# A change to a kernel

A Trainium2 kernel in raw Bass. Each change is traced through the code before it is run; then its result is given, and at the end why.

## The inputs

From the reference program:

~~~python
kernel_name = 'mk_recurrent_d2_jaxref_r8_cf61c7'
~~~

The reference program's inputs, by name, type and shape:

~~~text
L0_attn_x: float32 [1, 1024, 512]
L0_attn_Wqk_w: float32 [128, 512]
L0_attn_Wqk_b: float32 [128]
L0_attn_Wv_w: float32 [64, 512]
L0_attn_Wv_b: float32 [64]
L0_attn_Wo_w: float32 [512, 64]
L0_attn_Wo_b: float32 [512]
L0_ffn_W_base: float32 [512, 512]
L0_ffn_b_base: float32 [512]
L0_ffn_W_router: float32 [8, 512]
L0_ffn_A: float32 [8, 16, 512]
L0_ffn_B: float32 [8, 512, 16]
L1_attn_Wq: float32 [4096, 512]
L1_attn_Wk: float32 [1024, 512]
L1_attn_Wv: float32 [1024, 512]
L1_attn_Wo: float32 [512, 4096]
L1_attn_q_norm_w: float32 [128]
L1_attn_k_norm_w: float32 [128]
L1_ffn_w_up_codes: int32 [704512]
L1_ffn_w_up_absmax: float32 [11008]
L1_ffn_b_up: float32 [1376]
L1_ffn_w_up_lora_a: float32 [512, 16]
L1_ffn_w_up_lora_b: float32 [16, 1376]
L1_ffn_w_down_codes: int32 [704512]
L1_ffn_w_down_absmax: float32 [11008]
L1_ffn_b_down: float32 [512]
L1_ffn_w_down_lora_a: float32 [1376, 16]
L1_ffn_w_down_lora_b: float32 [16, 512]
~~~

## The kernel

This version passes the check below. Parts that the changes do not touch are left out, as marked.

~~~python
import math
import numpy as np
import concourse.bass as bass
from concourse import mybir
from contextlib import ExitStack
F32 = mybir.dt.float32
F32R = mybir.dt.float32r
I32 = mybir.dt.int32
ALU = mybir.AluOpType
ACT = mybir.ActivationFunctionType
AX = mybir.AxisListType
P = 128
TOK, D = 1024, 512
NT, KT = TOK // P, D // P
H0, E0 = 8, 8
NEXP, RANK0 = 8, 16
HKV, GRP, HD = 8, 4, 128
FF, RANK1 = 1376, 16
FT = -(-FF // P)
LN_EPS, RMS_EPS = 1e-5, 1e-6
WQK_H, WQK_L = 0, 2048
WBASE_H, WBASE_L = 4096, 6144
NVAR = 256
WVAR_H, WVAR_L = 8192, 9216
WEXP_H, WEXP_L = 10240, 10752
WO0_H, WO0_L = 11264, 11776
QS, KS = 12288, 14336
VPAD_AT = (0, 1024, 2048, 3072, 8192, 9216, 4096, 5120)
W_H, W_L = 0, 5120
WOUT = KT * 768
QT = 10240
KTR = 12288
VN = 14336
PT = 16384
OT = 19456
ARENA = 21504
FW = (0, 5120, 2048)
LA_H, LA_L = 7168, 7680
X2 = 8192
LB_H, LB_L = 10240, 11648
DLA_H, DLA_L = 13056, 14464
DLB_H, DLB_L = 15872, 16384
XLA = 16896
ZT = 17920
C_ID = 0
C_TRI = C_ID + P
C_MASK = C_TRI + NEXP * NEXP
C_BQK = C_MASK + 4
C_QKW = C_BQK + 4
C_BUP = C_QKW + 2
C_SLOPE = C_BUP + FT
C_ISL = C_SLOPE + HKV * GRP
C_EXP = C_ISL + HKV * 5
C_BD = C_EXP + 9
NCONST = C_BD + D
R_BV, R_BO, R_BB = 0, 64, 64 + D
NROWS = 64 + 2 * D
# ... lines 58 to 61 left out
LINES = [(NF4[2 * k + 1] - NF4[2 * k], NF4[2 * k] - 2 * k * (NF4[2 * k + 1] - NF4[2 * k])) for k in range(8)]
DQN = 704
NDQ = FT * 1024 // DQN
RAWC = 768
def _cut(src, hi, lo, n, step):
    return [(src + a, hi + a, lo + a, min(step, n - a)) for a in range(0, n, step)]
# ... lines 68 to 73 left out
QFF = QL1 + 8 * HKV
FF_CHUNKS = ([(True, 0, LA_H, LA_L, 512, P)]
# ... lines 76 to 79 left out
FF_LA, FF_W, FF_LB, FF_DLA, FF_DLB = 1, (3, 5), 7, 9, 10
FF_EARLY = 7
NFFC = len(FF_CHUNKS)
SCORE_AT = {0: 0, 1: 1, 3: 2, 5: 3}
EXP_AT = {1: 0, 2: 1, 4: 2, 6: 3}
STEPS = NT * HKV
def slot_items(n):
    i = n % NT
    nk = i + 1
    group = {a: [kb for kb in range(nk) if 3 - (nk - 1 - kb) * 4 // nk == a] for a in range(4)}
    s1, s2 = n + 1 < STEPS, n + 2 < STEPS
    seq = []
    def put(*names, when=True):
        if when:
            seq.extend(names)
    put("V")
    put(("CH", 4), when=n > 0 and i == 1)
    for a in range(4):
        if a == 3:
            put("WO", when=n > 0 and i != 1)
        put(("S", a), when=s1)
        if a == 0:
            put("PQ", "PKV", when=s2)
        if a > 0:
            put(("NR", a - 1), when=s1)
        put(*[("T", kb) for kb in group[a]])
        put(("EX", a), when=s1)
        put(("CH", a + 5), when=n > 0 and i == 1 and a < 3)
        put(("CH", a), when=n < STEPS - NT and i == 5)
        if n >= STEPS - 2:
            put(("FC", a + 4 * (i - 6)), when=a + 4 * (i - 6) < FF_EARLY)
        if a == (1 if nk > 4 else 2):
            put("QN", when=s2)
        if a == 1:
            put("DA")
    put("QK", when=s2)
    put("WO", when=n > 0 and i == 1)
    put(("NR", 3), when=s1)
    put("E", "DB")
    return seq
T_LN0, T_QK, T_VAR, T_HW, T_ATT = 0, 8, 16, 24, 32
T_LN1 = T_ATT + 2 * H0 * NT
T_PRO = T_LN1 + NT
T_BASE = T_PRO + 6
S_ATT, S_PRO = NT, NT + 2 * H0 * 4
S_BASE = S_PRO + 4
W_PRO = NT
W_BASE = W_PRO + 2
PV_BASE = 2 * H0 * NT
OT_BASE = 2
EX_PRO = 2 * H0 * 4
EX_BASE = EX_PRO + 4
P_PER, V_PER = 56, 3
def _tables():
    t, s, w, pv = T_BASE, S_BASE, W_BASE, PV_BASE
    at = {}
    for n in range(STEPS):
        for x in slot_items(n):
            if x in ("PKV",) or x[0] == "T":
                at[n, x] = t
                t += 1
            elif x == "QK":
                at[n, "QT"], at[n, "KT"] = t, t + 1
                t += 2
            elif x[0] == "S":
                at[n, x] = s
                s += 1
            elif x in ("PQ", "WO"):
                at[n, x] = w
                w += 1
        at[n, "last"] = t - 1
        for kb in range(n % NT + 1):
            at[n, ("PV", kb)] = pv
            pv += 1
    at[STEPS, "WO"] = w
    return at, t, s, w + 1, pv
AT, T_END, S_END, W_END, PV_END = _tables()
def w1_place(c):
    return (c * 768, 768) if c < 4 else (WOUT + (c - 4) * 512, 512)
def at(g, i, name):
    if isinstance(g, int):
        return AT[8 * g + i, name]
    return g * (AT[8 + i, name] - AT[i, name]) + AT[i, name]
def hold(eng, sem, value, passed):
    eng.wait_ge(sem, value)
    if not isinstance(value, int):
        eng.sem_inc(passed, 1)
class Tally:
    def __init__(self, eng, sem, passed):
        self.eng, self.sem, self.passed, self.base, self.n = eng, sem, passed, 0, 0
    def done(self, ins):
        ins.then_inc(self.sem, 1)
        self.n += 1
    def settle(self):
        hold(self.eng, self.sem, self.base + self.n, self.passed)
    def link(self, ins):
        self.done(ins)
        self.settle()
def slots(eng, tallies, slot):
    slot(0, 0)
    start = [t.n for t in tallies]
    probe = []
    with eng.Fori(0, HKV - 1) as g:
        for t in tallies:
            t.n = 0
            t.base = t.per * g + start[tallies.index(t)]
        for i in range(1, NT + 1):
            slot(g, i)
        for t in tallies:
            assert t.n == t.per, (t.n, t.per)
            probe.append(t.n)
    for t, s in zip(tallies, start):
        t.base, t.n = 0, s + (HKV - 1) * t.per
    for i in range(1, NT):
        slot(HKV - 1, i)
def program(nc, x, w0, w1, codes, absmax, lora, consts, rows, rel, out):
    with ExitStack() as ctx:
        def sb(name, shape, dt=F32):
            return ctx.enter_context(nc.sbuf_tensor(name, shape, dt))
        def sem(name):
            return ctx.enter_context(nc.semaphore(name))
        x1_dram = nc.dram_tensor("x1_scratch", (TOK, D), F32, kind="Internal").ap()
        wd_dram = nc.dram_tensor("dequantised", (P, FT * 1024), F32, kind="Internal").ap()
        XT = sb("XT", [P, 2, KT, TOK], F32R)
        R = sb("R", [P, ARENA], F32R)
        G = sb("G", [P, NT * D])
        PB = sb("PB", [P, 2, 4, TOK])
        REL = sb("REL", [P, TOK])
        RAW = sb("RAW", [P, 2, RAWC])
        QN = sb("QN", [P, 5 * HD])
        VS = sb("VS", [P, 4, HD])
        DQ = sb("DQ", [P, 4, DQN])
        C = sb("C", [P, NCONST])
        JUNK = sb("JUNK", [P, 10, HD], mybir.dt.bfloat16)
        NM = sb("NM", [P, 8])
        SM = sb("SM", [P, 8])
        RI = sb("RI", [P, 8])
        SQ = sb("SQ", [P, 2, 5])
        SQB = sb("SQB", [P, 2, 5])
        SQC = sb("SQC", [P, 2, 5])
        INV = sb("INV", [P, 2, 5])
        SLC = sb("SLC", [P, 4])
        QKW = sb("QKW", [P, 2])
        ST = sb("ST", [P, 2, 6])
        MV = sb("MV", [P, 2, 2])
        VE = sb("VE", [P, 2])
        RSTD = sb("RSTD", [P, 2])
        CMP = sb("CMP", [P, 2, 512])
        RT = sb("RT", [P, 8, 64])
        LA = DQ[:, :, :].rearrange("p a n -> p (a n)")
        HN = LA[:, 0:1024]
        VN0 = LA[:, 1024:1536]
        ROWS = LA[:, 1536:1536 + NROWS]
        PBF = PB[:, :, :, :].rearrange("p a b n -> p (a b n)")
        XS = [PBF[:, t * D:(t + 1) * D] for t in range(4)]
        XN = [PBF[:, (4 + t) * D:(5 + t) * D] for t in range(4)]
        TMP = [PBF[:, (8 + t) * D:(9 + t) * D] for t in range(6)]
        CODES = DQ[:, 0, :].bitcast(I32)
        Y_AT = (6, 7, 14, 15)
        IDENT = C[:, C_ID:C_ID + P]
        S = [ctx.enter_context(nc.psum_tensor(f"S{k}", [P, 1024], F32)) for k in range(2)]
        T = [ctx.enter_context(nc.psum_tensor(f"T{k}", [P, 512], F32)) for k in range(2)]
        VB = ctx.enter_context(nc.psum_tensor("VB", [P, 512], F32))
        WB = ctx.enter_context(nc.psum_tensor("WB", [P, 512], F32))
# ... lines 244 to 254 left out
        t_full = sem("t_full")
        t_act = sem("t_act")
        t_free = sem("t_free")
        s_full = sem("s_full")
        s_free = sem("s_free")
        w_full = sem("w_full")
        w_free = sem("w_free")
# ... lines 262 to 301 left out
        p_passed = sem("p_passed")
        block = ctx.enter_context(nc.Block())
        def y_bank(t):
            return S[t // 2 % 2][:, t % 2 * 512:(t % 2 + 1) * 512]
        def r(off, n, p=P):
            return R[0:p, off:off + n]
        def rf(off, n, p=P):
            return R[0:p, off:off + n].bitcast(F32)
# ... lines 310 to 314 left out
            def raw(q, src, rows_=P):
                if q >= 2:
                    sp.wait_ge(split, q - 1)
                n = src.shape[-1]
                sp.dma_start(RAW[0:rows_, q % 2, 0:n], src).then_inc(in_raw[q % 2], 16)
# ... lines 320 to 333 left out
            def w1_chunk(g, c):
                q = QL1 + c
                a, n = w1_place(c)
                if isinstance(g, int):
                    raw(q + 8 * g, w1[g * P:(g + 1) * P, a:a + n])
                else:
                    sp.wait_ge(split, g * 8 + q - 1)
                    sp.dma_start(RAW[:, q % 2, 0:n], w1[bass.ds(g * P, P), a:a + n]).then_inc(in_raw[q % 2], 16)
# ... lines 342 to 355 left out
            def ff_chunk(q):
                lowrank, src, _, _, n, np_ = FF_CHUNKS[q]
                raw(QFF + q, (lora if lowrank else wd_dram)[0:np_, src:src + n], np_)
            def load_codes(g, i):
                if isinstance(g, int):
                    cc = (8 * g + i) // 4
                    if cc:
                        sp.wait_ge(dq_selected, cc)
                    else:
                        sp.wait_ge(xn_ready, 2 * NT)
                        sp.wait_ge(t_free, T_LN1 + NT)
                    sp.dma_start(CODES, codes[cc * P:(cc + 1) * P, :]).then_inc(in_codes, 16)
                else:
                    sp.wait_ge(dq_selected, g * 2 + i // 4)
                    sp.dma_start(CODES, codes[bass.ds(g * (2 * P) + i // 4 * P, P), :]).then_inc(in_codes, 16)
            def slot(g, i):
                jj = i % 4
                if jj == 0:
                    load_codes(g, i)
                if i == 1:
                    w1_chunk(g, 6)
                    w1_chunk(g, 7)
                if not (isinstance(g, int) and g == HKV - 1):
                    if i == 2:
                        w1_chunk(g + 1, 0)
                        w1_chunk(g + 1, 1)
                    if i == 5:
                        w1_chunk(g + 1, 2)
                        w1_chunk(g + 1, 3)
                    if i == 6:
                        w1_chunk(g + 1, 4)
                        w1_chunk(g + 1, 5)
                elif i >= 5:
                    if i == 5:
                        sp.wait_ge(out_dq, 16 * (2 * 1024 // DQN + 2))
                    for q in {5: (0, 1), 6: (2, 3, 4), 7: (5, 6)}[i]:
                        ff_chunk(q)
                if jj == 0 and not (isinstance(g, int) and 8 * g + i == 0):
                    sp.wait_ge(dq_scaled, g * 2 + (i // 4 + 1))
                    sp.dma_start(wd_dram[:, bass.ds(g * (2 * DQN) + (i // 4 - 1) * DQN, DQN)], DQ[:, 1, :])\
                        .then_inc(out_dq, 16)
                if jj == 3:
                    sp.wait_ge(dq_selected, g * 2 + i // 4 + 1)
                    sp.dma_start(DQ[:, 3, :], absmax[bass.ds(g * (2 * P) + i // 4 * P, P), :]).then_inc(in_absmax, 16)
# ... lines 400 to 427 left out
        def _(pool):
# ... lines 429 to 431 left out
            def low_half(q, hi, lo, n, np_=P):
                hold(pool, w_high, q + 1, p_passed)
                e.tensor_tensor(r(lo, n, np_), RAW[0:np_, q % 2, 0:n], rf(hi, n, np_), ALU.subtract).then_inc(split, 1)
            def rstd(t):
                k = t % 2
                hold(pool, var_ready, t + 1, p_passed)
                ch.link(e.tensor_scalar(VE[:, k:k + 1], MV[:, k, 1:2], 1.0, LN_EPS, ALU.mult, ALU.add))
                e.tensor_tensor(RSTD[:, k:k + 1], VE[:, k:k + 1], C[:, C_EXP:C_EXP + 1], ALU.pow).then_inc(rstd_ready, 1)
            def divide(m, a, L, count, scale):
                k = m % 2 * 4 + a
                hold(pool, exp_done, count, p_passed)
                ch.link(e.tensor_tensor(RI[:, k:k + 1], SM[:, k:k + 1], C[:, C_EXP + 5:C_EXP + 6], ALU.pow))
                e.tensor_scalar(PB[:, m % 2, a, 0:L], PB[:, m % 2, a, 0:L], RI[:, k:k + 1], scale,
                                ALU.mult, ALU.mult).then_inc(probs_ready, 1)
            def inverse_rms(g, m, count):
                k = m % 2
                hold(pool, squares, count, p_passed)
                ch.link(e.tensor_scalar(SQB[:, k, :], SQ[:, k, :], 1.0 / HD, RMS_EPS, ALU.mult, ALU.add))
                ch.link(e.tensor_tensor(SQC[:, k, :], SQB[:, k, :], C[:, C_EXP:C_EXP + 5], ALU.pow))
                e.tensor_tensor(INV[:, k, :], SQC[:, k, :], C[:, bass.ds(g * 5 + C_ISL, 5)], ALU.mult)\
                    .then_inc(inv_ready, 1)
# ... lines 453 to 462 left out
            def pad_values(b, nb):
                whole = r(VPAD_AT[b], nb * 1024).rearrange("p (b n) -> p b n", b=nb)
                for h in range(H0):
                    o = h * P + 2 * E0 * h
                    hi_ap, lo_ap = whole[:, :, o:o + E0], whole[:, :, o + E0:o + 2 * E0]
                    ch.link(e.tensor_copy(hi_ap, src[:, b:b + nb, h, :]))
                    e.tensor_tensor(lo_ap, src[:, b:b + nb, h, :], hi_ap.bitcast(F32), ALU.subtract)\
                        .then_inc(vpad_ready, 1)
# ... lines 471 to 484 left out
            def w1_low(c):
                off, n = w1_place(c)
                low_half(QL1 + c, W_H + off, W_L + off, n)
            for t in range(NT + 1):
                if t < NT:
                    hold(pool, tmp_ready, t + 1, p_passed)
                    hold(pool, in_x[t % 4], 16 * (t // 4 + 3), p_passed)
                    e.tensor_tensor(XS[t % 4], XS[t % 4], TMP[t % 4], ALU.add).then_inc(x1_ready, 1)
                if t:
                    rstd(NT + t - 1)
# ... lines 495 to 502 left out
            def slot(g, i):
                n0 = g * 8 + i
                known = 8 * g + i if isinstance(g, int) else i
                L = (i + 1) % NT * P + P
                for it in slot_items(known if isinstance(g, int) else i):
                    if it == "V":
                        b = i % NT
                        if i < 2:
                            hold(pool, t_act, T_PRO + 3 * i + 1, p_passed)
                        if i >= 2:
                            hold(pool, t_act, at(g, i - 2, "PKV") + 1, p_passed)
                        elif i == 1:
                            hold(pool, t_act, g * 60 + (AT[NT - 1, "PKV"] - 60 + 1), p_passed)
                        if i == NT:
                            hold(pool, pv_done, at(g, NT - 1, ("PV", 0)) + 1, p_passed)
                        elif i:
                            hold(pool, pv_done, g * 36 + (AT[NT - 1, ("PV", b)] - 36 + 1), p_passed)
                        k = i % 4
                        ch.link(e.tensor_copy(r(VN + b * P, P), VS[:, k, :]))
                        e.tensor_tensor(r(VN + TOK + b * P, P), VS[:, k, :], rf(VN + b * P, P), ALU.subtract)\
                            .then_inc(v_split, 1)
                    elif it[0] == "NR":
                        a = it[1]
                        divide(i + 1, a, L, n0 * 4 + (EX_BASE + a + 1), 1.0)
                    elif it == "PKV":
                        inverse_rms(g + (i + 2) // 8, i + 2, n0 * 5 + 15)
            slots(pool, [ch], slot)
            hold(pool, w_full, W_END, p_passed)
            for q in range(FF_EARLY, NFFC):
                _, _, hi, lo, n, np_ = FF_CHUNKS[q]
                low_half(QFF + q, hi, lo, n, np_)
            for u in range(2, 2 * FT):
                hold(pool, fw_high, u - 1, p_passed)
                k = FW[u % 3]
# ... lines 537 to 539 left out
        def _(act):
            e = nc.scalar
            act.wait_ge(in_const, 16)
            def high_xt(k, t):
                act.wait_ge(t_full, k + 1)
                e.activation(XT[:, 0, :, t * P:(t + 1) * P], T[k % 2][:, :].rearrange("p (k n) -> p k n", k=KT),
                             ACT.Copy).then_inc(t_act, 1)
            def high_half(q, hi, n, np_=P, count=None):
                act.wait_ge(in_raw[q % 2], 16 * (q // 2 + 1) if count is None else count)
                e.activation(r(hi, n, np_), RAW[0:np_, q % 2, 0:n], ACT.Copy).then_inc(w_high, 1)
            for t in range(NT):
# ... lines 551 to 554 left out
            for u in range(8):
# ... lines 556 to 558 left out
                if u >= 2:
                    act.wait_ge(t_free, k - 1)
                e.activation(TMP[u % 2], T[k % 2][:, :], ACT.Identity, bias=C[:, C_BQK + blk:C_BQK + blk + 1])\
                    .then_inc(t_act, 1)
            for t in range(NT):
                k = T_VAR + t
                act.wait_ge(t_full, k + 1)
                e.activation(HN[:, t * P:(t + 1) * P], T[k % 2][:, 64:192], ACT.Copy).then_inc(t_act, 1)
            act.wait_ge(row_ready, 1)
            e.activation(RT[:, 2, :], RT[:, 1, :], ACT.Exp).then_inc(row_exp, 1)
            for t in range(NT):
                k = T_HW + t
                act.wait_ge(t_full, k + 1)
                if t >= 2:
                    act.wait_ge(s_full, t - 1)
                e.activation(r(OT + t % 2 * 256, P), T[k % 2][:, 0:P], ACT.Copy).then_inc(t_act, 1)
                if t >= 1:
                    act.wait_ge(y_ready, t)
# ... lines 577 to 583 left out
            def high_pt(k, c):
                act.wait_ge(t_full, k + 1)
                if isinstance(c, int) and c < 3:
                    pass
                else:
                    act.wait_ge(pv_done, c - 2)
                return T[k % 2]
            def exp0(n, a):
                u = n * 4 + a
                act.wait_ge(max_ready, u + 1)
                if n >= 2 and a == 0:
                    act.wait_ge(t_full, T_ATT + (n - 1) * NT)
                if u == 4:
                    act.wait_ge(gate_done, NT)
                k = n % 2 * 4 + a
                e.activation(PB[:, n % 2, a, :], S[u % 2][:, :], ACT.Exp, bias=NM[:, k:k + 1],
                             accum_out=SM[:, k:k + 1]).then_inc(exp_done, 1)
            for a in range(4):
                exp0(0, a)
            for n in range(2 * H0):
                for kb in range(NT):
# ... lines 605 to 607 left out
                    if c >= 3:
                        act.wait_ge(pv_done, c - 2)
                    e.activation(r(PT + c % 3 * 1024, 512), T[k % 2][:, :], ACT.Copy).then_inc(t_act, 1)
                    if kb in EXP_AT and n + 1 < 2 * H0:
                        exp0(n + 1, EXP_AT[kb])
# ... lines 613 to 622 left out
            def sum_squares(m, wcount, k):
                act.wait_ge(w_full, wcount)
                for a in range(4):
                    e.activation(JUNK[:, m % 2 * 5 + a, :], WB[:, a * HD:(a + 1) * HD], ACT.Square,
                                 accum_out=SQ[:, m % 2, a:a + 1]).then_inc(squares, 1)
                return k
            def squares_k(m, tcount, tk):
                act.wait_ge(t_full, tcount)
                e.activation(JUNK[:, m % 2 * 5 + 4, :], tk[:, 0:HD], ACT.Square, accum_out=SQ[:, m % 2, 4:5]).then_inc(squares, 1)
                e.activation(VS[:, m % 4, :], tk[:, HD:2 * HD], ACT.Copy).then_inc(t_act, 1)
            def high_qk(m, tq, tk, bq, bk):
                act.wait_ge(t_full, tq)
                e.activation(r(QT + m % 2 * 1024, 512), bq[:, :], ACT.Copy, scale=QKW[:, 0:1]).then_inc(t_act, 1)
                act.wait_ge(t_full, tk)
                e.activation(r(KTR + m % NT * P, P), bk[:, 0:P], ACT.Copy, scale=QKW[:, 1:2]).then_inc(t_act, 1)
            def exp1(m, a, L, count):
                act.wait_ge(s_free, count)
                k = m % 2 * 4 + a
                e.activation(PB[:, m % 2, a, 0:L], PB[:, m % 2, a, 0:L], ACT.Exp, scale=-1.0, bias=NM[:, k:k + 1],
                             accum_out=SM[:, k:k + 1]).then_inc(exp_done, 1)
# ... lines 643 to 664 left out
            def slot(g, i):
                known = 8 * g + i if isinstance(g, int) else i
                n0 = g * 8 + i
                L = (i + 1) % NT * P + P
                for it in slot_items(known):
                    if it[0] == "T":
                        kb = it[1]
                        c = at(g, i, ("PV", kb))
                        act.wait_ge(t_full, at(g, i, it) + 1)
                        act.wait_ge(pv_done, c - 2)
                        e.activation(r(PT + AT[i, ("PV", kb)] % 3 * 1024, 512), T[AT[known, it] % 2][:, :],
                                     ACT.Copy).then_inc(t_act, 1)
                    elif it[0] == "EX":
                        exp1(i + 1, it[1], L, at(g, i, ("S", it[1])) + (1 - S_PRO))
                    elif it == "PQ":
                        sum_squares(i + 2, at(g, i, "PQ") + 1, None)
                    elif it == "PKV":
                        squares_k(i + 2, at(g, i, "PKV") + 1, T[AT[known, "PKV"] % 2])
                    elif it == "QK":
                        high_qk(i + 2, at(g, i, "QT") + 1, at(g, i, "KT") + 1,
                                T[AT[known, "QT"] % 2], T[AT[known, "KT"] % 2])
                    elif it == "E":
                        act.wait_ge(pv_done, at(g, i, ("PV", i % NT)) + 1)
                        e.activation(r(OT + i % 2 * 1024, 512), VB[:, :], ACT.Copy).then_inc(ot_high, 1)
                    elif it[0] == "CH":
                        c = it[1]
                        if c == 0:
                            act.wait_ge(t_full, at(g, i, "PKV") + 1)
                        if c == 4:
                            act.wait_ge(w_full, at(g, i, "PQ"))
                        q = QL1 + c
                        high_half(q, W_H + w1_place(c)[0], w1_place(c)[1],
                                  count=(g + (c < 4)) * 64 + 16 * (q // 2 + 1))
                    elif it[0] == "FC":
                        _, _, hi, _, n, np_ = FF_CHUNKS[it[1]]
                        high_half(QFF + it[1], hi, n, np_)
                    elif it == "DA":
                        lines(g, i, 0)
                    elif it == "DB":
                        lines(g, i, 1)
            slots(act, [], slot)
            def high_xla(tg):
                k = T_END + tg * (FT + 1)
                act.wait_ge(t_full, k + 1)
                e.activation(r(XLA, 512, RANK1), T[k % 2][0:RANK1, :], ACT.Copy).then_inc(t_act, 1)
            def high_fw(u):
                act.wait_ge(in_fw[u % 2], 16 * (u // 2))
                if u >= 3:
                    act.wait_ge(x2_ready, u - 2)
                e.activation(r(FW[u % 3], 1024), PBF[:, u % 2 * 1024:(u % 2 + 1) * 1024], ACT.Copy).then_inc(fw_high, 1)
            high_xla(0)
            act.wait_ge(w_full, W_END)
            for q in range(FF_EARLY, NFFC):
                _, _, hi, _, n, np_ = FF_CHUNKS[q]
                high_half(QFF + q, hi, n, np_)
            for tg in range(2):
                k = T_END + tg * (FT + 1)
                for j in range(FT):
# ... lines 723 to 725 left out
                    if u >= 2:
                        act.wait_ge(t_free, T_END + (u - 2) // FT * (FT + 1) + (u - 2) % FT + 2)
                    e.activation(PBF[:, 2048 + u % 2 * 512:2560 + u % 2 * 512], T[kk % 2][:, :], ACT.Relu,
                                 bias=C[:, C_BUP + j:C_BUP + j + 1]).then_inc(t_act, 1)
                    if u + 2 < 2 * FT:
                        high_fw(u + 2)
# ... lines 732 to 740 left out
        def _(dve):
# ... lines 742 to 744 left out
            def stats(t, src):
                k = t % 2
                ch.link(e.bn_stats(ST[:, k, :], src))
                e.bn_aggr(MV[:, k, :], ST[:, k, :]).then_inc(var_ready, 1)
            def apply(t, src, slot_):
                k = t % 2
                dve.wait_ge(var_ready, t + 1)
                dve.wait_ge(rstd_ready, t + 1)
                e.tensor_scalar(XN[slot_], src, MV[:, k, 0:1], RSTD[:, k:k + 1], ALU.subtract, ALU.mult)\
                    .then_inc(xn_ready, 1)
            def low_xt(k, t):
                dve.wait_ge(t_act, k + 1)
                e.tensor_tensor(XT[:, 1, :, t * P:(t + 1) * P], T[k % 2][:, :].rearrange("p (k n) -> p k n", k=KT),
                                XT[:, 0, :, t * P:(t + 1) * P].bitcast(F32), ALU.subtract).then_inc(t_free, 1)
            dve.wait_ge(in_const, 16)
            ch.done(e.tensor_scalar(QKW[:, 0:1], C[:, C_QKW:C_QKW + 1], 1.0 / math.sqrt(HD), None, ALU.mult))
# ... lines 761 to 775 left out
            for u in range(8):
                blk, nt = u // 2, u % 2
                k = T_QK + u
                dve.wait_ge(t_act, k + 1)
                dve.wait_ge(t_free, k)
                m = C_MASK + 2 * (blk // 2)
                hi = r(PT + u % 2 * 512, 512)
# ... lines 783 to 795 left out
            def by_e(k):
                return RT[:, k, :].rearrange("p (t e) -> p t e", e=NEXP)
            def over_e(a):
                return a.unsqueeze(2).to_broadcast([P, NT, NEXP])
# ... lines 800 to 807 left out
            def cmp4(k):
                return CMP[:, k, :].rearrange("p (t e j) -> p t e j", e=NEXP, j=NEXP)
# ... lines 810 to 824 left out
            def ffn0_out(t):
                dve.wait_ge(s_full, t + 1)
                e.tensor_tensor(G[:, t * D:(t + 1) * D], y_bank(t), ROWS[:, R_BB:R_BB + D], ALU.add)\
                    .then_inc(y_ready, 1)
            def gate(t):
                dve.wait_ge(y_tanh, t + 1)
                e.scalar_tensor_tensor(G[:, t * D:(t + 1) * D], TMP[2 + t % 2], 1.0, G[:, t * D:(t + 1) * D],
                                       ALU.add, ALU.mult).then_inc(gate_done, 1)
# ... lines 833 to 844 left out
            def max0(n, a):
                u = n * 4 + a
                dve.wait_ge(s_full, S_ATT + u + 1)
                k = n % 2 * 4 + a
                if n >= 2:
                    dve.wait_ge(exp_done, u - 7)
                e.tensor_reduce(NM[:, k:k + 1], S[u % 2][:, :], AX.X, ALU.max, negate=True).then_inc(max_ready, 1)
            def low_pt(k, c, bank, kc):
                dve.wait_ge(t_act, k)
                o = PT + kc % 3 * 1024
                e.tensor_tensor(r(o + 512, 512), bank[:, :], rf(o, 512), ALU.subtract).then_inc(t_free, 1)
# ... lines 856 to 895 left out
            def copy_k(tcount, tk, tprev):
                dve.wait_ge(t_act, tcount)
                dve.wait_ge(t_full, tprev)
                e.tensor_copy(QN[:, 4 * HD:5 * HD], tk[:, 0:HD]).then_inc(t_free, 1)
            def scale_qk(m, icount, tcopy):
                dve.wait_ge(inv_ready, icount)
                dve.wait_ge(t_free, tcopy)
                k = m % 2
                e.tensor_tensor(QN[:, 0:4 * HD].rearrange("p (a n) -> p a n", a=4),
                                WB[:, :].rearrange("p (a n) -> p a n", a=4),
                                INV[:, k, 0:4].unsqueeze(2).to_broadcast([P, 4, HD]), ALU.mult).then_inc(w_free, 1)
                e.tensor_scalar(QN[:, 4 * HD:5 * HD], QN[:, 4 * HD:5 * HD], INV[:, k, 4:5], None, ALU.mult)\
                    .then_inc(qk_ready, 1)
            def low_qk(m, tq, tk, bq, bk):
                o = QT + m % 2 * 1024
                dve.wait_ge(t_act, tq)
                e.scalar_tensor_tensor(r(o + 512, 512), bq[:, :], QKW[:, 0:1], rf(o, 512), ALU.mult, ALU.subtract)\
                    .then_inc(t_free, 1)
                o = KTR + m % NT * P
                dve.wait_ge(t_act, tk)
                e.scalar_tensor_tensor(r(o + TOK, P), bk[:, 0:P], QKW[:, 1:2], rf(o, P), ALU.mult, ALU.subtract)\
                    .then_inc(t_free, 1)
            def bias_max(m, a, L, scount, bank):
                hold(dve, s_full, scount, v_passed)
                k = m % 2 * 4 + a
                e.tensor_tensor_reduce(out=PB[:, m % 2, a, 0:L], in0=bank[:, 0:L], in1=REL[:, TOK - L:TOK],
                                       scale=SLC[:, a:a + 1], scalar=3.0e38, op0=ALU.add, op1=ALU.min,
                                       accum_out=NM[:, k:k + 1]).then_inc(s_free, 1)
# ... lines 924 to 948 left out
            def slot(g, i):
                known = 8 * g + i if isinstance(g, int) else i
                n0 = g * 8 + i
                L = (i + 1) % NT * P + P
                for it in slot_items(known):
                    if it[0] == "S":
                        a = it[1]
                        if i == 7 and a == 0:
                            ch.link(e.tensor_scalar(SLC[:, :], C[:, bass.ds(g * 4 + (C_SLOPE + 4), 4)], -1.0, None, ALU.mult))
                        if a == 0 and i > 0:
                            prev = (at(g, i - 1, "last") + 1) if i >= 1 else None
                            dve.wait_ge(t_full, prev)
                        bias_max(i + 1, a, L, at(g, i, it) + 1, S[AT[known, it] % 2])
                    elif it[0] == "T":
                        low_pt(at(g, i, it) + 1, None, T[AT[known, it] % 2], AT[i, ("PV", it[1])])
                    elif it == "WO":
                        dve.wait_ge(w_full, at(g, i, "WO") + 1)
                        t = (i - 1) % NT
                        dve.wait_ge(w_free, at(g, i, "WO"))
                        e.tensor_tensor(G[:, t * D:(t + 1) * D], G[:, t * D:(t + 1) * D], WB[:, :], ALU.add)\
                            .then_inc(w_free, 1)
                    elif it == "PKV":
                        prev = T_BASE if known == 0 and isinstance(g, int) else at(g, i - 1, "KT") + 1
                        copy_k(at(g, i, "PKV") + 1, T[AT[known, "PKV"] % 2], prev)
                    elif it == "QN":
                        scale_qk(i + 2, n0 + 3, at(g, i, "PKV") + 1)
                    elif it == "QK":
                        low_qk(i + 2, at(g, i, "QT") + 1, at(g, i, "KT") + 1,
                               T[AT[known, "QT"] % 2], T[AT[known, "KT"] % 2])
                    elif it == "E":
                        o = OT + i % 2 * 1024
                        dve.wait_ge(ot_high, n0 + 3)
                        e.tensor_tensor(r(o + 512, 512), VB[:, :], rf(o, 512), ALU.subtract).then_inc(ot_low, 1)
                    elif it[0] in ("CH", "FC"):
                        if it[0] == "CH":
                            hi, n = w1_place(it[1])
                            q, np_, hi, lo = QL1 + it[1], P, W_H + hi, W_L + hi
                            dve.wait_ge(w_high, (g + (it[1] < 4)) * 8 + q + 1)
                        else:
                            _, _, hi, lo, n, np_ = FF_CHUNKS[it[1]]
                            q = QFF + it[1]
                            dve.wait_ge(w_high, q + 1)
                        e.tensor_tensor(r(lo, n, np_), RAW[0:np_, q % 2, 0:n], rf(hi, n, np_), ALU.subtract)\
                            .then_inc(split, 1)
                    elif it == "DA":
                        combine(g, i, 0)
                    elif it == "DB":
                        combine(g, i, 1)
            slots(dve, [ch], slot)
            dve.wait_ge(in_absmax, NDQ * 16)
            e.tensor_tensor(DQ[:, 1, :], DQ[:, 1, :], DQ[:, 3, :], ALU.mult).then_inc(dq_scaled, 1)
            dve.wait_ge(w_full, W_END)
            dve.wait_ge(w_free, W_END - 1)
            e.tensor_tensor(G[:, 7 * D:8 * D], G[:, 7 * D:8 * D], WB[:, :], ALU.add).then_inc(w_free, 1)
            def low_xla(tg):
                k = T_END + tg * (FT + 1)
                dve.wait_ge(t_act, k + 1)
                e.tensor_tensor(r(XLA + 512, 512, RANK1), T[k % 2][0:RANK1, :], rf(XLA, 512, RANK1), ALU.subtract)\
                    .then_inc(t_free, 1)
            def y_of(u):
                tt = u % 4
                dve.wait_ge(d_full, u + 1)
                y = PBF[:, Y_AT[tt] * D:(Y_AT[tt] + 1) * D]
                e.tensor_tensor(y, S[tt // 2][:, tt % 2 * D:(tt % 2 + 1) * D], C[:, C_BD:C_BD + D], ALU.add)\
                    .then_inc(y_ready, 1)
            def result(u):
                tt = u % 4
                dve.wait_ge(y_ready, NT + u + 1)
                dve.wait_ge(y_tanh, NT + u + 1)
                y = PBF[:, Y_AT[tt] * D:(Y_AT[tt] + 1) * D]
                ch.link(e.scalar_tensor_tensor(y, DQ[:, tt, 0:D], 1.0, y, ALU.add, ALU.mult))
                ch.link(e.scalar_tensor_tensor(y, y, 0.5, G[:, u * D:(u + 1) * D], ALU.mult, ALU.mult))
                dve.wait_ge(in_x1[tt], 16 * (u // 4 + 1))
                xx = PBF[:, (8 + tt) * D:(9 + tt) * D]
                e.tensor_tensor(xx, xx, y, ALU.add).then_inc(out_done, 1)
                dve.wait_ge(out_done, u + 1)
            low_xla(0)
            for tg in range(2):
                k = T_END + tg * (FT + 1)
                for j in range(FT):
# ... lines 1029 to 1031 left out
                    src = PBF[:, 2048 + u % 2 * 512:2560 + u % 2 * 512]
                    dve.wait_ge(t_act, kk + 1)
                    if u >= 2:
                        dve.wait_ge(x2_ready, u - 1)
                    ch.link(e.tensor_copy(r(o, 512), src))
                    e.tensor_tensor(r(o + 512, 512), src, rf(o, 512), ALU.subtract).then_inc(t_free, 1)
                    if tg and j < 4:
                        result(j)
# ... lines 1040 to 1052 left out
        def _(pe):
            e = nc.tensor
            def mm3(dst, lh, ll, rh, rl, start, stop):
                e.matmul(dst, lh, rh, start=start, stop=False)
                e.matmul(dst, lh, rl, start=False, stop=False)
                return e.matmul(dst, ll, rh, start=False, stop=stop)
            def xt(half, kt, a, n):
                return XT[:, half, kt, a:a + n]
            def ring(k):
                if isinstance(k, int) and k < 2:
                    return
                pe.wait_ge(t_free, k - 1)
            def transpose_x(k, t, count):
                ring(k)
                pe.wait_ge(xn_ready, count)
                for kt in range(KT):
                    last = e.transpose(T[k % 2][:, kt * P:(kt + 1) * P], XN[t % 4][:, kt * P:(kt + 1) * P], IDENT)
                last.then_inc(t_full, 1)
            pe.wait_ge(in_const, 16)
            for t in range(NT):
# ... lines 1073 to 1094 left out
            def base(t):
                if t >= 4:
                    pe.wait_ge(y_ready, t - 3)
                for kt in range(KT):
                    c = kt * 512
                    mm3(y_bank(t), xt(0, kt, t * P, P), xt(1, kt, t * P, P), r(WBASE_H + c, D),
                        r(WBASE_L + c, D), kt == 0, False)
# ... lines 1102 to 1105 left out
            def transpose_hn(t):
                k = T_HW + t
                ring(k)
                e.transpose(T[k % 2][:, 0:P], HN[:, t * P:(t + 1) * P], IDENT).then_inc(t_full, 1)
# ... lines 1110 to 1148 left out
            for n in range(2 * H0):
                for kb in range(NT):
# ... lines 1151 to 1157 left out
                    for a in range(4):
                        last = e.transpose(T[k % 2][:, a * P:(a + 1) * P], PB[:, n % 2, a, kb * P:(kb + 1) * P], IDENT)
                    last.then_inc(t_full, 1)
                    if c >= 2:
                        values0(c - 2)
            values0(2 * H0 * NT - 2)
            values0(2 * H0 * NT - 1)
            for t in range(NT):
# ... lines 1166 to 1168 left out
                if t:
                    pe.wait_ge(w_free, t)
                o = OT + qg * 1024 + t % 4 * P
                mm3(WB[:, :], r(o, P), r(o + 512, P), r(WO0_H, D), r(WO0_L, D), True, True).then_inc(w_full, 1)
                if t >= 2:
                    transpose_x(T_LN1 + t - 2, t - 2, NT + t - 1)
            for t in (NT - 2, NT - 1):
                transpose_x(T_LN1 + t, t, NT + t + 1)
            def project_q(m, wait_w, chunks):
                pe.wait_ge(w_free, wait_w)
                for kt in range(KT):
                    pe.wait_ge(split, chunks + kt + 1)
                    c = kt * 768
                    last = mm3(WB[:, :], xt(0, kt, m % NT * P, P), xt(1, kt, m % NT * P, P), r(W_H + c, 512),
                               r(W_L + c, 512), kt == 0, kt == KT - 1)
                last.then_inc(w_full, 1)
            def project_kv(m, k, bank):
                ring(k)
                for kt in range(KT):
                    c = kt * 768 + 512
                    last = mm3(bank[:, 0:256], xt(0, kt, m % NT * P, P), xt(1, kt, m % NT * P, P), r(W_H + c, 256),
                               r(W_L + c, 256), kt == 0, kt == KT - 1)
                last.then_inc(t_full, 1)
            def transpose_qk(count, kq, kk, bq, bk):
                pe.wait_ge(qk_ready, count)
                ring(kq)
                for a in range(4):
                    last = e.transpose(bq[:, a * P:(a + 1) * P], QN[:, a * HD:(a + 1) * HD], IDENT)
                last.then_inc(t_full, 1)
                ring(kk)
                e.transpose(bk[:, 0:P], QN[:, 4 * HD:5 * HD], IDENT).then_inc(t_full, 1)
            def scores1(m, a, L, wait_s, wait_t, bank):
                if a == 0:
                    pe.wait_ge(t_free, wait_t)
                if wait_s is not None:
                    pe.wait_ge(s_free, wait_s)
                q = QT + m % 2 * 1024 + a * P
                for c in range(0, L, 512):
                    w = min(512, max(256, L - c))
                    last = mm3(bank[:, c:c + w], r(q, P), r(q + 512, P), r(KTR + c, w), r(KTR + TOK + c, w), True, True)
                last.then_inc(s_full, 1)
            pe.wait_ge(t_free, T_LN1 + NT)
            for m in range(2):
                project_q(m, NT + m, QL1)
# ... lines 1213 to 1219 left out
            def values1(g, i, kb):
                known = 8 * g + i if isinstance(g, int) else i
                pe.wait_ge(t_free, at(g, i, ("T", kb)) + 1)
                if kb == 0:
                    pe.wait_ge(ot_low, g * 8 + i + 2)
                if kb == i % NT:
                    pe.wait_ge(v_split, g * 8 + i + 1)
                o = PT + AT[i, ("PV", kb)] % 3 * 1024
                mm3(VB[:, :], r(VN + kb * P, P), r(VN + TOK + kb * P, P), r(o, 512), r(o + 512, 512),
                    kb == 0, kb == i % NT).then_inc(pv_done, 1)
            def output1(g, count_ot, wait_w, m, first):
                pe.wait_ge(ot_low, count_ot)
                pe.wait_ge(w_free, wait_w)
                for a in range(GRP):
                    if first:
                        pe.wait_ge(split, g * 8 + (QL1 + 5 + a))
                    o = OT + m % 2 * 1024 + a * P
                    w = WOUT + a * 512
                    last = mm3(WB[:, :], r(o, P), r(o + 512, P), r(W_H + w, 512), r(W_L + w, 512), a == 0, a == 3)
                last.then_inc(w_full, 1)
            def slot(g, i):
                known = 8 * g + i if isinstance(g, int) else i
                L = (i + 1) % NT * P + P
                started = False
                for it in slot_items(known):
                    if it[0] == "S":
                        prev = T_BASE if known == 0 and isinstance(g, int) else at(g, i - 1, "KT") + 1
                        u = at(g, i, it)
                        scores1(i + 1, it[1], L, u - (1 + S_PRO), prev, S[AT[known, it] % 2])
                    elif it[0] == "T":
                        kb = it[1]
                        k = at(g, i, it)
                        if not started:
                            pe.wait_ge(probs_ready, (g * 8 + i) * 4 + EX_BASE)
                            started = True
                        ring(k)
                        bank = T[AT[known, it] % 2]
                        for a in range(4):
                            last = e.transpose(bank[:, a * P:(a + 1) * P], PB[:, i % 2, a, kb * P:(kb + 1) * P], IDENT)
                        last.then_inc(t_full, 1)
                        if kb >= 2:
                            values1(g, i, kb - 2)
                    elif it == "WO":
                        output1(g if i <= NT else g, g * 8 + i + 2, at(g, i, "WO"), i - 1, i == 1)
                    elif it == "PQ":
                        project_q(i + 2, at(g, i, "PQ"), (g + (i + 2) // 8) * 8 + QL1)
                    elif it == "PKV":
                        project_kv(i + 2, at(g, i, "PKV"), T[AT[known, "PKV"] % 2])
                    elif it == "QK":
                        transpose_qk(g * 8 + i + 3, at(g, i, "QT"), at(g, i, "KT"),
                                     T[AT[known, "QT"] % 2], T[AT[known, "KT"] % 2])
                    elif it == "E":
                        for kb in range(max(0, i % NT - 1), i % NT + 1):
                            values1(g, i, kb)
            slots(pe, [], slot)
            output1(HKV - 1, STEPS + 2, W_END - 1, STEPS - 1, False)
            def product_xla(tg):
                k = T_END + tg * (FT + 1)
                ring(k)
                for kt in range(KT):
                    last = mm3(T[k % 2][:, :], r(LA_H + kt * P, P), r(LA_L + kt * P, P), xt(0, kt, tg * 512, 512),
                               xt(1, kt, tg * 512, 512), kt == 0, kt == KT - 1)
                last.then_inc(t_full, 1)
            pe.wait_ge(split, QFF + FF_LA)
            product_xla(0)
            for tg in range(2):
                k = T_END + tg * (FT + 1)
                def up(j):
# ... lines 1288 to 1297 left out
                    if j == 0:
                        pe.wait_ge(t_free, k + 1)
                        pe.wait_ge(split, QFF + FF_LB)
                    mm3(T[kk % 2][:, :], r(LB_H + j * P, P, RANK1), r(LB_L + j * P, P, RANK1), r(XLA, 512, RANK1),
                        r(XLA + 512, 512, RANK1), False, True).then_inc(t_full, 1)
                def down(j):
                    u, kk = tg * FT + j, k + 1 + j
                    pe.wait_ge(t_free, kk + 1)
                    if tg and j == 0:
                        pe.wait_ge(y_ready, NT + 4)
                        pe.wait_ge(z_low, 1)
                    if not tg and j == 0:
                        pe.wait_ge(ot_low, STEPS + 2)
                        pe.wait_ge(s_free, S_END - S_PRO)
                        pe.wait_ge(split, QFF + FF_DLA)
                    o, w = X2 + u % 2 * 1024, FW[u % 3]
# ... lines 1314 to 1331 left out
def kernel(**inputs):
# ... lines 1333 to 1335 left out
    def tiles(w):
        k = w.shape[0] // P
        return w.reshape(k, P, -1).transpose(1, 0, 2).reshape(P, -1)
# ... lines 1339 to 1358 left out
    def ff_layout(up, down):
        up = np.pad(up.reshape(FF, D), ((0, pad), (0, 0))).reshape(FT, P, KT, P).transpose(3, 0, 2, 1)
        down = np.pad(down.reshape(D, FF), ((0, 0), (0, pad))).reshape(D, FT, P).transpose(2, 1, 0)
        both = np.concatenate([up.reshape(P, FT, D), down], 2).reshape(P, NDQ, DQN)
        return both.transpose(1, 0, 2).reshape(NDQ * P, DQN)
    codes = ff_layout(a["L1_ffn_w_up_codes"], a["L1_ffn_w_down_codes"])
    absmax = ff_layout(np.repeat(a["L1_ffn_w_up_absmax"], 64), np.repeat(a["L1_ffn_w_down_absmax"], 64))
    def wide(w):
        return np.pad(w, ((0, 0), (0, P - w.shape[1])))
    def tall(w):
        return np.pad(w, ((0, P - w.shape[0]), (0, 0)))
# ... lines 1370 to 1396 left out
    args = [nc.dram_tensor(k, v.shape, mybir.dt.from_np(v.dtype), kind="ExternalInput").ap() for k, v in arrays.items()]
    out = nc.dram_tensor("out", (TOK, D), F32, kind="ExternalOutput").ap()
# ... lines 1399 to 1402 left out
~~~

## The check

Each version is built for the chip and then run in the instruction-level simulator with its race detector on. The run must end, and the outputs must be finite and agree with the reference within bounds. A version can fail by a data race, a semaphore race, a deadlock, NaN or inf, wrong values, a read of memory that it has not written, or a refusal by the build. The simulator fills memory that was never written with NaN and refuses most reads of bytes that still belong to an earlier tile. The race detector takes semaphore waits and drains, with what follows from them, as order. Queue order serves between TensorE's matmuls and transposes, except in the row-tile case below; on another engine it does not order a compute instruction's write after an earlier compute instruction's read, whatever the distance. It also counts as data races, when nothing orders them, two engines on one PSUM bank and 32-partition quadrant, reads included; two matmuls from different row tiles of one tiling mode into one bank and quadrant; and two Pool instructions in which different Q7 cores both read or both write the same 16 partitions, the cores being counted from each operand's start partition. A wait on an engine's compute instruction covers its earlier compute instructions. Most reads of SBUF or PSUM bytes last written under another tensor's name are refused, padding included.

## Change 1, to the kernel above

~~~diff
--- before.py
+++ after.py
@@ -135,7 +135,7 @@
     at = {}
     for n in range(STEPS):
         for x in slot_items(n):
-            if x in ("PKV",) or x[0] == "T":
+            if x in ("PKV", "WO") or x[0] == "T":
                 at[n, x] = t
                 t += 1
             elif x == "QK":
@@ -144,16 +144,17 @@
             elif x[0] == "S":
                 at[n, x] = s
                 s += 1
-            elif x in ("PQ", "WO"):
+            elif x == "PQ":
                 at[n, x] = w
                 w += 1
         at[n, "last"] = t - 1
         for kb in range(n % NT + 1):
             at[n, ("PV", kb)] = pv
             pv += 1
-    at[STEPS, "WO"] = w
-    return at, t, s, w + 1, pv
-AT, T_END, S_END, W_END, PV_END = _tables()
+    return at, t, s, w, pv
+AT, T_LAST, S_END, W_END, PV_END = _tables()
+T_END = T_LAST + 1
+T_PER = AT[9, "PKV"] - AT[1, "PKV"]
 def w1_place(c):
     return (c * 768, 768) if c < 4 else (WOUT + (c - 4) * 512, 512)
 def at(g, i, name):
@@ -512,7 +513,7 @@
                         if i >= 2:
                             hold(pool, t_act, at(g, i - 2, "PKV") + 1, p_passed)
                         elif i == 1:
-                            hold(pool, t_act, g * 60 + (AT[NT - 1, "PKV"] - 60 + 1), p_passed)
+                            hold(pool, t_act, g * T_PER + (AT[NT - 1, "PKV"] - T_PER + 1), p_passed)
                         if i == NT:
                             hold(pool, pv_done, at(g, NT - 1, ("PV", 0)) + 1, p_passed)
                         elif i:
@@ -527,7 +528,7 @@
                     elif it == "PKV":
                         inverse_rms(g + (i + 2) // 8, i + 2, n0 * 5 + 15)
             slots(pool, [ch], slot)
-            hold(pool, w_full, W_END, p_passed)
+            hold(pool, t_full, T_END, p_passed)
             for q in range(FF_EARLY, NFFC):
                 _, _, hi, lo, n, np_ = FF_CHUNKS[q]
                 low_half(QFF + q, hi, lo, n, np_)
@@ -678,6 +679,9 @@
                         exp1(i + 1, it[1], L, at(g, i, ("S", it[1])) + (1 - S_PRO))
                     elif it == "PQ":
                         sum_squares(i + 2, at(g, i, "PQ") + 1, None)
+                    elif it == "WO":
+                        act.wait_ge(t_act, at(g, i, "WO"))
+                        act.sem_inc(t_act, 1)
                     elif it == "PKV":
                         squares_k(i + 2, at(g, i, "PKV") + 1, T[AT[known, "PKV"] % 2])
                     elif it == "QK":
@@ -691,7 +695,7 @@
                         if c == 0:
                             act.wait_ge(t_full, at(g, i, "PKV") + 1)
                         if c == 4:
-                            act.wait_ge(w_full, at(g, i, "PQ"))
+                            act.wait_ge(t_full, at(g, i, "PKV"))
                         q = QL1 + c
                         high_half(q, W_H + w1_place(c)[0], w1_place(c)[1],
                                   count=(g + (c < 4)) * 64 + 16 * (q // 2 + 1))
@@ -712,8 +716,10 @@
                 if u >= 3:
                     act.wait_ge(x2_ready, u - 2)
                 e.activation(r(FW[u % 3], 1024), PBF[:, u % 2 * 1024:(u % 2 + 1) * 1024], ACT.Copy).then_inc(fw_high, 1)
+            act.wait_ge(t_act, T_LAST)
+            act.sem_inc(t_act, 1)
             high_xla(0)
-            act.wait_ge(w_full, W_END)
+            act.wait_ge(t_full, T_END)
             for q in range(FF_EARLY, NFFC):
                 _, _, hi, _, n, np_ = FF_CHUNKS[q]
                 high_half(QFF + q, hi, n, np_)
@@ -962,11 +968,11 @@
                     elif it[0] == "T":
                         low_pt(at(g, i, it) + 1, None, T[AT[known, it] % 2], AT[i, ("PV", it[1])])
                     elif it == "WO":
-                        dve.wait_ge(w_full, at(g, i, "WO") + 1)
+                        dve.wait_ge(t_full, at(g, i, "WO") + 1)
                         t = (i - 1) % NT
-                        dve.wait_ge(w_free, at(g, i, "WO"))
-                        e.tensor_tensor(G[:, t * D:(t + 1) * D], G[:, t * D:(t + 1) * D], WB[:, :], ALU.add)\
-                            .then_inc(w_free, 1)
+                        dve.wait_ge(t_free, at(g, i, "WO"))
+                        e.tensor_tensor(G[:, t * D:(t + 1) * D], G[:, t * D:(t + 1) * D],
+                                        T[AT[known, "WO"] % 2][:, :], ALU.add).then_inc(t_free, 1)
                     elif it == "PKV":
                         prev = T_BASE if known == 0 and isinstance(g, int) else at(g, i - 1, "KT") + 1
                         copy_k(at(g, i, "PKV") + 1, T[AT[known, "PKV"] % 2], prev)
@@ -997,9 +1003,9 @@
             slots(dve, [ch], slot)
             dve.wait_ge(in_absmax, NDQ * 16)
             e.tensor_tensor(DQ[:, 1, :], DQ[:, 1, :], DQ[:, 3, :], ALU.mult).then_inc(dq_scaled, 1)
-            dve.wait_ge(w_full, W_END)
-            dve.wait_ge(w_free, W_END - 1)
-            e.tensor_tensor(G[:, 7 * D:8 * D], G[:, 7 * D:8 * D], WB[:, :], ALU.add).then_inc(w_free, 1)
+            dve.wait_ge(t_full, T_LAST + 1)
+            dve.wait_ge(t_free, T_LAST)
+            e.tensor_tensor(G[:, 7 * D:8 * D], G[:, 7 * D:8 * D], T[T_LAST % 2][:, :], ALU.add).then_inc(t_free, 1)
             def low_xla(tg):
                 k = T_END + tg * (FT + 1)
                 dve.wait_ge(t_act, k + 1)
@@ -1227,16 +1233,16 @@
                 o = PT + AT[i, ("PV", kb)] % 3 * 1024
                 mm3(VB[:, :], r(VN + kb * P, P), r(VN + TOK + kb * P, P), r(o, 512), r(o + 512, 512),
                     kb == 0, kb == i % NT).then_inc(pv_done, 1)
-            def output1(g, count_ot, wait_w, m, first):
+            def output1(g, count_ot, k, bank, m, first):
                 pe.wait_ge(ot_low, count_ot)
-                pe.wait_ge(w_free, wait_w)
+                ring(k)
                 for a in range(GRP):
                     if first:
                         pe.wait_ge(split, g * 8 + (QL1 + 5 + a))
                     o = OT + m % 2 * 1024 + a * P
                     w = WOUT + a * 512
-                    last = mm3(WB[:, :], r(o, P), r(o + 512, P), r(W_H + w, 512), r(W_L + w, 512), a == 0, a == 3)
-                last.then_inc(w_full, 1)
+                    last = mm3(bank[:, :], r(o, P), r(o + 512, P), r(W_H + w, 512), r(W_L + w, 512), a == 0, a == 3)
+                last.then_inc(t_full, 1)
             def slot(g, i):
                 known = 8 * g + i if isinstance(g, int) else i
                 L = (i + 1) % NT * P + P
@@ -1260,7 +1266,7 @@
                         if kb >= 2:
                             values1(g, i, kb - 2)
                     elif it == "WO":
-                        output1(g if i <= NT else g, g * 8 + i + 2, at(g, i, "WO"), i - 1, i == 1)
+                        output1(g, g * 8 + i + 2, at(g, i, "WO"), T[AT[known, "WO"] % 2], i - 1, i == 1)
                     elif it == "PQ":
                         project_q(i + 2, at(g, i, "PQ"), (g + (i + 2) // 8) * 8 + QL1)
                     elif it == "PKV":
@@ -1272,7 +1278,7 @@
                         for kb in range(max(0, i % NT - 1), i % NT + 1):
                             values1(g, i, kb)
             slots(pe, [], slot)
-            output1(HKV - 1, STEPS + 2, W_END - 1, STEPS - 1, False)
+            output1(HKV - 1, STEPS + 2, T_LAST, T[T_LAST % 2], STEPS - 1, False)
             def product_xla(tg):
                 k = T_END + tg * (FT + 1)
                 ring(k)
~~~

### Trace

1. Hunks in order.
- `_tables`: "WO" takes a number in the T ring instead of the WB counter. `at[STEPS, "WO"]` goes, `T_END = T_LAST + 1`, `T_PER` is new.
- Pool "V": the period 60 becomes `T_PER`.
- Pool tail: `w_full, W_END` becomes `t_full, T_END`.
- ACT "WO": a new wait on `t_act` and a `sem_inc`.
- ACT "CH" 4: waits `t_full` instead of `w_full`.
- ACT tail: a dummy increment for T_LAST and a `t_full` wait.
- DVE "WO" and DVE tail: read T[k % 2], with `t_full` and `t_free`.
- PE `output1`: `ring(k)`, a T bank, `t_full`; both callers follow.

2. Numbering. Slot n has nk "T" items, "PKV", QT and KT, plus "WO" for n > 0. Slots 1..8 have 36 + 24 + 8 = 68 items, so T_PER = PKV(9) - PKV(1) = 68. This is even, so `T[AT[known, it] % 2]` names the same bank on every trip of g. Slot 0 has 4 items; slot 1 has 6, with WO last, since "WO" at i == 1 follows "QK".

3. Is every `at(g, i, name)` still linear? For i in 1..8 the differences span eight slots that each have a WO: 68. For i = 0 slot 0 is special.
KT(8) - KT(0): slots 1..7 hold 35 + 21 + 7 = 63, and slot 8 holds 1 + 3 + 1 = 5 ending at KT, so 68. "last" gives 68 too. These serve `at(g, i - 1, "KT")` and `at(g, i - 1, "last")` at i = 1.
PKV(8) - PKV(0) is 4 + 63 = 67, not 68. The one user is pool's `hold(pool, t_act, at(g, i - 2, "PKV") + 1, p_passed)` at i = 2. At g = 1 it is exact. At g = 2 it gives PKV(0) + 134 + 1 where PKV(16) + 1 = PKV(0) + 135 + 1 is needed. At g = 6 it is 5 short. At g = 7 the integer branch reads AT[56] exactly.

4. Does the short wait expose VS? At i = 2 pool copies `VS[:, 2, :]`, which ACT wrote in slot 8g by `e.activation(VS[:, m % 4, :], ...)` with m % 4 = 2. Before this V, pool went through slot 8g+1, where `divide` holds `exp_done` at n0*4 + EX_BASE + a + 1. With n0 = 8g+1 and EX_BASE = 68, that is the exp1 of slot 8g+1, item a. The prologue gives 64 + 4 counts, then four per slot, so the value is exact. That exp1 follows the slot 8g VS copy in ACT's order, and a wait on an engine's compute instruction covers its earlier compute instructions. Pool's holds run in program order. So VS is ordered although the wait itself is weak. All `t_act` increments come from ACT in one order, so a lower threshold is no semaphore ambiguity either. Closed by `hold(pool, exp_done, count, p_passed)`.

5. Pool's i == 1 wait: g*68 + AT[7, PKV] - 67. At g = 1 it is PKV(7) + 1; at g = 7 it is PKV(7) + 6*68 + 1 = PKV(55) + 1, right. At g = 0: PKV(7) = T_BASE + 4 + 51, so the value is T_BASE - 12, met early; the hold at T_PRO + 4 guards that trip. The number of holds is unchanged, so `p_passed` keeps its count.

6. Ring on the T banks. WO item k: PE waits `t_free >= k - 1`, so item k-2 on that bank has been read by DVE, and by ACT too because DVE's read followed `t_act`. When item k-2 is itself a WO, only DVE reads it, and it increments `t_free` on that read. DVE waits `t_full >= k + 1` and `t_free >= k`. Item k+2 waits `t_free >= k + 1`, DVE's add. ACT never touches the bank for item k. Each T is 512 fp32, exactly a 2 KiB bank, so items k and k+1 lie in different banks. The Trainium skill says engines must be kept apart by bank and quadrant; this chain does so. The add has one PSUM input, which is legal for VectorE.

7. Is the dummy increment ordered? `act.wait_ge(t_act, at(g, i, "WO"))` lets it run only when items 0..k-1 have all incremented, so an ACTIVATE still in flight cannot be overtaken. Later ACTIVATEs issue after it. Slot 1: PKV, T, T, QT, KT give five before WO; ACT issued all five already. A later DVE wait of k+2 therefore needs the real ACTIVATE of item k+1. The increment does not signal data, and DVE's WO uses `t_full` for data. Closed.

8. Can the ring deadlock? PE, ACT, DVE and pool walk the same `slot_items`. At WO PE needs `ot_low >= n + 2`, the previous slot's E, and DVE's item k-2, earlier in the list. DVE before WO needs S, PKV, T and QN results from earlier PE items. ACT's wait concerns its own earlier work. In slot 2 DVE waits `last(1) + 1`, PE's WO of slot 1, already issued and consumed in slot 1. With values after WO, `t_free >= T(kb) + 1` may include WO's add, and PE issued that WO first. No cycle.

9. WB without WO. PQ of slot n has number W_BASE + n; `w_free` has NT + 2 + n after `scale_qk` of slot n-1. `project_q` waits that, so ACT's squares (before `inv_ready`) and DVE's scale are done. The difference PQ(8) - PQ(0) is 8, uniform.

10. Weight overwrite at CH 4. In slot i = 1, PKV is the first T item, so `t_full >= PKV(n)` means KT of slot n-1 is done. WO of slot n-1 (i = 0) precedes its QK on PE, so the old weights at WOUT have been read. Chunks 5..7 follow on ACT, and DVE's low half follows through `w_high`. OT reuse: ACT's E waits the slot's last PV, which PE issues after the earlier WO. Closed.

11. Tail. PE's last output is item T_LAST, with `ring(T_LAST)` and `ot_low`. ACT raises `t_act` to T_LAST + 1 = T_END and DVE raises `t_free` to T_END. `high_xla(0)` then waits `t_full >= T_END + 1`, consistent with `product_xla(0)` on number T_END. ACT and pool write FF chunks after `t_full >= T_END`, so after the last WO read its weights. In slots 62 and 63, PKV and QK are absent but nothing asks for them: S at n = 62 uses KT(61), which exists.

12. Left-out lines (`lines`, `combine`, `down` and the unlabelled gaps) cannot be checked for another use of the old counts. The printed users agree.

13. The riskiest access is pool's VS read at i = 2 for g = 2..6, whose own wait is 1 to 5 short; `exp_done` in the preceding slot closes it. The new T bank reads are closed by `ring(k)` and `t_free`. No failure follows from the printed lines, so a pass is forecast.

Verdict before the run: it passes the check (chance of passing: 84 in 100).

### Result

The version passed the check.

## Why change 1 passed

A near version failed with a semaphore race:

~~~text
SemaphoreRace: DVE (I-4533) waits for semaphore $126 t_act >= 182, which can be met by Activation (I-2547) (incremented it to 182) and also by Activation (I-2552) (incremented it to 184): on hardware the wait may pass after either.
~~~

From that version to this one:

~~~diff
--- before.py
+++ after.py
@@ -681,4 +681,5 @@
                         sum_squares(i + 2, at(g, i, "PQ") + 1, None)
                     elif it == "WO":
+                        act.wait_ge(t_act, at(g, i, "WO"))
                         act.sem_inc(t_act, 1)
                     elif it == "PKV":
@@ -716,4 +717,5 @@
                     act.wait_ge(x2_ready, u - 2)
                 e.activation(r(FW[u % 3], 1024), PBF[:, u % 2 * 1024:(u % 2 + 1) * 1024], ACT.Copy).then_inc(fw_high, 1)
+            act.wait_ge(t_act, T_LAST)
             act.sem_inc(t_act, 1)
             high_xla(0)
~~~

The place most likely to break is ACT's "WO" item, which reads no bank and only keeps `t_act` in step with the shared numbering. The line that keeps it right is `act.wait_ge(t_act, at(g, i, "WO"))` before `act.sem_inc(t_act, 1)`.

The constants give T_BASE = 174, so slot 0 takes 174 to 177 and slot 1 takes PKV 178, T 179 and 180, QT 181, KT 182, WO 183. The message's wait `t_act >= 182` is therefore likely the QT wait in DVE's `low_qk`. I-2547 would be the QT activation, and I-2552, which reaches 184, the bare increment of item 183.

The message shows the rule: an increment that a wait did not count but that could also meet it must be ordered after the wait or after the increments that the wait counted, and here the bare increment was ordered after neither. The Trainium skill's PSUM page gives the mechanism: a sequencer-only instruction waits for earlier ones to be dispatched, not completed. With 181 items done, the bare increment could make 182 while ACT is still writing QT. DVE would then subtract a stale `rf(o, 512)`; that is not run.

With the wait, item 183 counts only after 183 increments. The tail's `act.wait_ge(t_act, T_LAST)` guards the same pattern; the message does not name it.

Bank reuse is ordered separately by `ring(k)` and DVE's `t_free`.

On a chip. No chip run of this version is shown, and a pass in the simulator leaves that open.

The trace in hindsight. The forecast was right. Step 7 decided it: the increment runs only when items 0..k-1 have incremented, so an ACTIVATE in flight cannot be overtaken. That is the line the near version lacked.

Recounts agree: T_PER is 68, PKV(8) - PKV(0) is 67, and pool's wait at i = 2 falls 1 to 5 short for g = 2 to 6.

Step 13 called that VS read the riskiest, while the near version broke at step 7's place. The result settles the doubt about the VS read for the check: `exp_done` in the preceding slot covers it. Step 12 names the left-out lines and guesses at none.

To carry over. When an engine keeps a shared count in step with a bare `sem_inc`, check that it first waits for its own earlier increments on that semaphore, or is otherwise ordered after them or after the waits that count them, because a sequencer-only increment can overtake an ACTIVATE still in flight.
